# A change to a kernel

A Trainium2 kernel in raw Bass. Each change is traced through the code before it is run; then its result is given, and at the end why.

## The inputs

From the reference program:

~~~python
kernel_name = 'mk_prb_d1_jaxref_r4_78d7f6'
_drawn_inputs = setup_inputs
def setup_inputs(seed: int=0):
    np.random.seed(seed)
    _w = jnp.asarray
    def _L0_attn_setup():
        import jax, jax.numpy as jnp
        import numpy as np
        D_MODEL = 256
        D_STATE = 16
        D_CONV = 4
        EXPAND = 2
        D_INNER = D_MODEL * EXPAND
        B_SZ = 2
        SEQ = 1024
        key = jax.random.key(seed)
        ks = jax.random.split(key, 11)
        rn = lambda i, shape, scale=1.0: jax.random.normal(ks[i], shape, jnp.float32) * scale
        return {'x': rn(0, (B_SZ, SEQ, D_MODEL)), 'W_in': rn(1, (D_MODEL, D_INNER), D_MODEL ** (-0.5)), 'b_in': rn(2, (D_INNER,), 0.01), 'conv_w': rn(3, (D_INNER, 1, D_CONV), 0.1), 'conv_b': rn(4, (D_INNER,), 0.01), 'A': rn(5, (D_STATE, D_STATE), 0.1), 'Bp': rn(6, (D_STATE,)), 'Cp': rn(7, (D_STATE,)), 'Dp': rn(8, (1,)), 'W_out': rn(9, (D_INNER, D_MODEL), D_INNER ** (-0.5)), 'b_out': rn(10, (D_MODEL,), 0.01)}
    _L0_attn_in = _L0_attn_setup()
    def _L0_ffn_setup():
        import jax, jax.numpy as jnp
        import numpy as np
        NUM_HEADS = 16
        TOP_K = 2
        key = jax.random.key(seed)
        ks = jax.random.split(key, 5)
        B, S, D, E = (4, 512, 256, 8)
        scale = 0.02
        return {'x': jax.random.normal(ks[0], (B, S, D), dtype=jnp.float32), 'W_qkv': jax.random.normal(ks[1], (D, 3 * D), dtype=jnp.float32) * scale, 'b_qkv': jnp.zeros((3 * D,), dtype=jnp.float32), 'W_gate': jax.random.normal(ks[2], (D, E), dtype=jnp.float32) * scale, 'b_gate': jnp.zeros((E,), dtype=jnp.float32), 'W_experts': jax.random.normal(ks[3], (E, D, D), dtype=jnp.float32) * scale, 'b_experts': jnp.zeros((E, D), dtype=jnp.float32)}
    _L0_ffn_in = _L0_ffn_setup()
    _d = {'L0_attn_x': _L0_attn_in['x'], 'L0_attn_W_in': _L0_attn_in['W_in'], 'L0_attn_b_in': _L0_attn_in['b_in'], 'L0_attn_conv_w': _L0_attn_in['conv_w'], 'L0_attn_conv_b': _L0_attn_in['conv_b'], 'L0_attn_A': _L0_attn_in['A'], 'L0_attn_Bp': _L0_attn_in['Bp'], 'L0_attn_Cp': _L0_attn_in['Cp'], 'L0_attn_Dp': _L0_attn_in['Dp'], 'L0_attn_W_out': _L0_attn_in['W_out'], 'L0_attn_b_out': _L0_attn_in['b_out'], 'L0_ffn_W_qkv': _L0_ffn_in['W_qkv'], 'L0_ffn_b_qkv': _L0_ffn_in['b_qkv'], 'L0_ffn_W_gate': _L0_ffn_in['W_gate'], 'L0_ffn_b_gate': _L0_ffn_in['b_gate'], 'L0_ffn_W_experts': _L0_ffn_in['W_experts'], 'L0_ffn_b_experts': _L0_ffn_in['b_experts']}
    _x0 = _d['L0_attn_x']
    _d['L0_attn_x'] = jax.random.normal(jax.random.fold_in(jax.random.key(seed), 1), (8, 512, 256), dtype=_x0.dtype)
    del _x0
    return _d
def setup_inputs(seed=0):
    import zlib
    import numpy as np
    out = dict(_drawn_inputs(seed))
    spreads = {'L0_ffn_b_qkv': (0.0, 0.1),
     'L0_ffn_b_gate': (0.0, 0.273),
     'L0_ffn_b_experts': (0.0, 0.361)}
    factors = {'L0_attn_b_in': 8.0, 'L0_attn_b_out': 6.082, 'L0_ffn_W_qkv': 4.433}
    for name, (base, spread) in spreads.items():
        noise = np.random.default_rng([zlib.crc32(name.encode()), seed]).standard_normal(out[name].shape)
        drawn = base * np.exp(spread * noise) if base else spread * noise
        out[name] = jnp.asarray(drawn.astype(out[name].dtype))
    for name, factor in factors.items():
        out[name] = (out[name] * factor).astype(out[name].dtype)
    return out
~~~

## The kernel

This version passes the check below. Parts that the changes do not touch are left out, as marked.

~~~python
from collections import namedtuple
from contextlib import ExitStack
import concourse.bass as bass
from concourse import mybir
F32 = mybir.dt.float32
F32R = mybir.dt.float32r
ALU = mybir.AluOpType
ACT = mybir.ActivationFunctionType
# ... lines 9 to 126 stand in the diff
        def sb(name, shape, dt=F32):
            return ctx.enter_context(nc.sbuf_tensor(name, shape, dt))
        def sem(name):
            return ctx.enter_context(nc.semaphore(name))
        def F(ap):
            return ap.bitcast(F32)
# ... lines 133 to 135 left out
        TB = ctx.enter_context(nc.psum_tensor("TB", [128, 2, 512], F32))
        qst = sb("qst", [128, 3, 2, 512], F32R)
        kst = sb("kst", [128, 3, 2, 512], F32R)
        Pt = sb("Pt", [128, NP, 2, 512])
        with ExitStack() as start:
# ... lines 141 to 143 left out
            halves = start.enter_context(nc.sbuf_tensor("halves", [128, 2, 256], F32R))
# ... lines 145 to 165 left out
        V = sb("V", [128, 2, 4, 16, 17])
        acc = sb("acc", [128, 3, 4, 256])
        xn = sb("xn", [128, 4, 256])
        xh = sb("xh", [128, 1024], F32R)
# ... lines 170 to 175 left out
        be = sb("be", [72, 256], F32R)
# ... lines 177 to 189 left out
        at = sb("at", [128, 256])
# ... lines 191 to 193 left out
        G = sb("G", [128, 6, 4, 8])
# ... lines 195 to 201 left out
        bhi = halves[32:42, 0, :]
        blo = halves[32:42, 1, :]
# ... lines 204 to 222 left out
        s_br, s_be = sem("bias_raw_in"), sem("be_in")
        s_out = sem("stored")
        s_S, s_ST, s_PV = sem("S_done"), sem("ST_done"), sem("PV_done")
# ... lines 226 to 229 left out
        s_ex, s_mh, s_ot = sem("exp_done"), sem("max_hi"), sem("ot_copied")
        s_xTh, s_V, s_qkh, s_zh = sem("xT_hi"), sem("V_copied"), sem("qk_hi"), sem("z_hi")
        s_th, s_yh, s_xh, s_mc = sem("tanh_done"), sem("y_hi"), sem("x_hi"), sem("mt_filled")
        s_pm0, s_Rh, s_bh = sem("decay_done"), sem("R_hi"), sem("b_hi")
        s_lo = [sem(f"w_lo{i}") for i in range(8)]
# ... lines 235 to 243 left out
        s_gate = {"DVE": sem("gate_vector"), "POOL": sem("gate_pool"), "ACT": sem("gate_scalar")}
        def kp_rows(w):
            return w.rearrange("(k p) n -> p k n", p=128)
        stages = [
            (Pt[:, 0, :, :], wqk, wqkh[:, :, :], wqkl[:, :, :], 1.0),
            (Pt[:, 1, :, :].rearrange("p a c -> p (a c)")[:, 0:528].rearrange("p (k n) -> p k n", k=2), wvg,
# ... lines 250 to 252 left out
            (Pt[:, 2, :, :], win, winh[:, :, :], winl[:, :, :], 1.0),
            (Pt[:, 3, :, :].rearrange("p a c -> p (a c)").rearrange("p (k n) -> p k n", k=4), wout, wouth[:, :, :], woutl[:, :, :], 0.5),
# ... lines 255 to 263 left out
        def full(kind, b, i):
            u = UNIT[kind, b, i]
            return s_full[u.bank], u.use
        def freed(kind, b, i):
            u = UNIT[kind, b, i]
            return s_free[u.bank], u.frees
# ... lines 270 to 276 stand in the diff
            return s_mr[g % 3], 64 * (g // 3 + 1)
        def x_loaded(b):
            return s_x[b % 3], 16 * (b // 3 if b % 3 == 0 else b // 3 + 1)
        block = ctx.enter_context(nc.Block())
        @block.tensor
        def _(e):
# ... lines 283 to 289 left out
            def unit(u):
                P, b, i = FB[u.bank], u.b, u.i
                if u.before is not None:
                    e.wait_ge(*bank_read(u.before))
                if u.kind == "X":
# ... lines 295 to 309 left out
                elif u.kind == "V":
                    if i == 0:
                        e.wait_ge(*freed("T", b, 1))
                        if b == 0:
                            e.wait_ge(s_lo[W_VG], 1)
# ... lines 315 to 317 left out
                elif u.kind == "Q":
                    half, w = divmod(i, 2)
                    if i == 0:
                        e.wait_ge(*freed("T", b, 1))
                        if b == 0:
                            e.wait_ge(s_lo[W_QK], 1)
# ... lines 324 to 337 left out
                elif u.kind == "Y":
                    if i == 0:
                        e.wait_ge(*freed("Z", b, 1))
# ... lines 341 to 383 left out
                ins.then_inc(s_full[u.bank], 1)
# ... lines 385 to 398 left out
            def score(t):
                g, a, jj = t // 8, t % 8 // 2, t % 2
                if t:
                    e.wait_ge(s_mx, t)
                if t % 8 == 0:
                    e.wait_ge(*stacked(g))
                for h in range(2):
                    rows = slice(64 * h, 64 * h + 48)
                    ins = e.matmul(SB[:, h, :], qst[rows, g % 3, jj, 128 * a:128 * a + 128], kst[rows, g % 3, jj, :],
                                   start=True, stop=True)
                ins.then_inc(s_S, 1)
            def turned(t):
                g, a, jj = t // 8, t % 8 // 2, t % 2
                if t:
                    e.wait_ge(s_ex, t)
                else:
                    e.wait_ge(s_kp, 1)
                if t % 8 == 0:
                    e.wait_ge(*max_rows(g))
                for h in range(2):
                    rows = slice(64 * h, 64 * h + 50)
                    ins = e.matmul(TB[:, h, :], kst[rows, g % 3, jj, 128 * a:128 * a + 128], qst[rows, g % 3, jj, :],
                                   start=True, stop=True)
                ins.then_inc(s_ST, 1)
            def values(m):
                g, a = m // 4, m % 4
                e.wait_ge(s_ex, 2 * m + 2)
                if a == 0:
                    if g:
                        e.wait_ge(s_ot, g)
                    else:
                        e.wait_ge(s_init, 1)
                        e.wait_ge(s_pc, 1)
                    if g % 4 == 0:
                        e.wait_ge(s_V, 4 * (g // 4) + 4)
                for j in range(4):
                    ins = e.matmul(OB[32 * j:32 * j + 17, :], V[:, g // 4 % 2, a, 4 * (g % 4) + j, :],
                                   Pt[:, (2 * m + j % 2) % NP, j // 2, :], start=(a == 0), stop=(a == 3))
                ins.then_inc(s_PV, 1)
            for s in range(9):
                krylov(s)
# ... lines 440 to 461 stand in the diff
            def split(w):
                stg, src, hi, lo, sc = stages[w]
                e.wait_ge(s_w[w], 16)
                e.activation(hi, stg, ACT.Copy, scale=sc).then_inc(s_hi[w], 1)
            def mt_copy(item, P, scale=None):
                if item >= NM:
                    e.wait_ge(s_mt, item - NM + 1)
                if scale is None:
                    return e.copy(mt[:, item % NM, :], P)
                return e.activation(mt[:, item % NM, :], P, ACT.Copy, scale=scale)
            def unit(u):
                P, b, i = FB[u.bank], u.b, u.i
                if u.kind in "PYG" or u.kind == "Z" and i == 0:
                    return
                e.wait_ge(s_full[u.bank], u.use)
                if u.kind == "X":
# ... lines 478 to 480 left out
                elif u.kind == "T":
                    if b == 1:
                        e.wait_ge(s_lo[W_E2 if i == 0 else W_E3], 1)
                    e.copy(xTh[b % 2][:, i, :], P[:, :]).then_inc(s_xTh, 1)
                elif u.kind == "V":
                    if b >= 2 and i == 0:
                        e.wait_ge(s_PV, 16 * (b - 1))
                    e.copy(V[:, b % 2, i, :, 0:16], P[:, 0:256].rearrange("p (h d) -> p h d", h=16)).then_inc(s_V, 1)
# ... lines 489 to 498 left out
                elif u.kind == "Z":
                    e.wait_ge(*full("Z", b, 0))
                    for f in range(2):
                        e.copy(zh[:, f, :], FB[UNIT["Z", b, f].bank][:, :]).then_inc(s_zh, 1)
                elif u.kind == "C":
                    if b:
                        e.wait_ge(*full("O", b - 1, 1))
                    e.copy(cT[:, :], P[0:72, :]).then_inc(s_free[u.bank], 1)
                elif u.kind == "M":
# ... lines 508 to 510 left out
                    for k in range(2):
                        c = 2 * e2 + k
                        mt_copy(u.item + k, P[:, 256 * k:256 * k + 256], cpad[:, b % 2, a, c:c + 1]).then_inc(s_mc, 1)
                elif u.kind == "O":
                    for k in range(2):
                        mt_copy(u.item + k, P[:, 256 * k:256 * k + 256]).then_inc(s_mc, 1)
                elif u.kind == "B":
                    if i == 0:
                        e.wait_ge(s_lo[W_E0], 1)
                        e.wait_ge(s_lo[W_E1], 1)
                    e.copy(Bt[:, i, :], P[:, :]).then_inc(s_free[u.bank], 1)
            def tanh(b, d):
                n = 4 * b + d
                e.wait_ge(*freed("Y", b, d))
                if n:
                    e.wait_ge(s_yl, n)
                else:
                    e.wait_ge(*full("B", 0, 3))
                e.activation(th[:, :], ys[:, d % 2, :], ACT.Tanh, scale=0.5).then_inc(s_th, 1)
            def y_hi(b, d):
                e.wait_ge(s_y, 4 * b + d + 1)
                if b:
                    e.wait_ge(*full("O", b - 1, d // 2 * 2 + 1))
                elif d == 0:
                    e.wait_ge(*full("B", 0, 3))
                e.copy(yh[:, d, :], th[:, :]).then_inc(s_yh, 1)
            def x_hi(b, a):
                e.wait_ge(s_xn, 4 * b + a + 1)
                if b and a == 0:
                    e.wait_ge(*full("Y", b - 1, 3))
                e.copy(xhn[:, a, :], xn[:, a, :]).then_inc(s_xh, 1)
            def krylov(s):
                P = TB[:, s % 2, :]
                m = 1 << s
                e.wait_ge(s_kx, s + 1)
# ... lines 546 to 566 stand in the diff
            e.dma_start(stages[W_QK][0], kp_rows(wqk)).then_inc(s_w[W_QK], 16)
            e.dma_start(stages[W_VG][0], kp_rows(wvg)).then_inc(s_w[W_VG], 16)
            e.wait_ge(s_c[C_A], 16)
            e.wait_ge(s_c[C_AT], 16)
# ... lines 571 to 575 left out
            e.wait_ge(s_id, 3)
            e.copy(kp[:, 256:768], TB[0:1, 1, :]).then_inc(s_kp, 1)
            e.wait_ge(s_kp, 1)
            e.wait_ge(s_c[C_DP], 16)
# ... lines 580 to 598 stand in the diff
                        e.wait_ge(*full("P", (g - 1) // 4, g - 1))
                    else:
# ... lines 601 to 619 stand in the diff
                stg, src, hi, lo, sc = stages[w]
                e.wait_ge(s_hi[w], 1)
                if w == W_OUT:
                    for a in range(4):
                        e.scalar_tensor_tensor(out=lo[:, a, :], in0=stg[:, a, :], scalar=sc, in1=F(hi)[:, a, :],
                                               op0=ALU.mult, op1=ALU.subtract).then_inc(s_lo[w], 1)
                else:
                    e.tensor_tensor(lo, stg, F(hi), ALU.subtract).then_inc(s_lo[w], 1)
            def conv(b, d, taps):
                u = UNIT["Y", b, d]
                P, y, n = FB[u.bank], ys[:, d % 2, :], 4 * b + d
                for s in taps:
                    if s == 0:
                        e.wait_ge(s_full[u.bank], u.use)
                        if n >= 2:
                            e.wait_ge(s_y, n - 1)
                        else:
                            e.wait_ge(*full("G", 0, 0))
                            e.wait_ge(s_Rl, 1)
                            e.wait_ge(*freed("B", 0, d))
                            if n == 0:
                                e.wait_ge(s_c[C_CW], 16)
                        if b == 0 and d >= 2:
                            e.wait_ge(*freed("B", 0, d))
                        ins = e.scalar_tensor_tensor(out=y, in0=P[:, :], scalar=cwc[:, d, 3:4], in1=Bt[:, d, :],
                                                     op0=ALU.mult, op1=ALU.add)
                    else:
                        e.wait_ge(s_cv, 3 * n + s)
                        ins = e.scalar_tensor_tensor(out=y[:, s:512], in0=P[:, 0:512 - s], scalar=cwc[:, d, 3 - s:4 - s],
                                                     in1=y[:, s:512], op0=ALU.mult, op1=ALU.add)
                    ins.then_inc(s_free[u.bank] if s == 3 else s_cv, 1)
            def unit(u):
                P, b, i = FB[u.bank], u.b, u.i
                if u.kind == "X":
                    e.wait_ge(s_mh, i + 1)
                    ins = e.tensor_tensor(ml[:, :], P[0:16, 0:128], F(mh[:, :]), ALU.subtract)
                elif u.kind == "P":
                    return normalise(i)
                elif u.kind == "T":
                    e.wait_ge(s_xTh, 2 * b + i + 1)
                    ins = e.tensor_tensor(xTl[b % 2][:, i, :], P[:, :], F(xTh[b % 2][:, i, :]), ALU.subtract)
                elif u.kind == "V":
                    e.wait_ge(s_V, 4 * b + i + 1)
                    if i == 0:
                        if b:
                            e.wait_ge(*gate_done(b - 1, "c"))
                        else:
                            e.wait_ge(s_c[C_BG], 16)
                    ins = e.tensor_tensor(G[:, 0, i, :], P[:, 256:264], bgb[:, :], ALU.add)
                elif u.kind == "Q":
                    half, w = divmod(i, 2)
                    m = 2 * w + half
                    e.wait_ge(s_qkh, 4 * b + i + 1)
                    ins = e.scalar_tensor_tensor(out=qkl[:, w, :], in0=P[:, :], scalar=bq[:, m:m + 1],
                                                 in1=F(qkh[:, w, :]), op0=ALU.add, op1=ALU.subtract)
                elif u.kind == "Z" and i == 1:
                    for f in range(2):
                        v = UNIT["Z", b, f]
                        e.wait_ge(s_zh, 2 * b + f + 1)
                        e.tensor_tensor(zl[:, f, :], FB[v.bank][:, :], F(zh[:, f, :]),
# ... lines 680 to 686 stand in the diff
                    ins = e.tensor_copy(srow[:, 3:515], P[0:1, :])
                else:
                    return
                ins.then_inc(s_free[u.bank], 1)
            def normalise(g):
                u = UNIT["P", g // 4, g]
                O4 = FB[u.bank][:, :].rearrange("p (a c) -> p a c", c=32)
                e.wait_ge(s_full[u.bank], u.use)
# ... lines 695 to 700 left out
                e.tensor_tensor(at[:, :].rearrange("p (a c) -> p a c", c=16), O4[:, :, 0:16],
                                rc[:, :].unsqueeze(2).to_broadcast([128, 16, 16]),
                                ALU.mult).then_inc(s_free[u.bank], 1)
            def gate(b, name):
                def bc(v):
                    return v.unsqueeze(2).to_broadcast([128, 4, 8])
                def after(*names):
                    for k in names:
                        e.wait_ge(*gate_done(b, k))
                src = 2 if name in ("x0", "q0") else 0
                if name == "m":
                    for a in range(4):
                        e.wait_ge(*freed("V", b, a))
# ... lines 714 to 736 left out
                else:
# ... lines 738 to 740 left out
                    ins = e.tensor_tensor(cst[:, :, 20:28], cpad[:, b % 2, :, :], F(cst[:, :, 0:8]), ALU.subtract)
                ins.then_inc(s_gate["DVE"], 1)
            def layer_norm(b, k):
                if 0 <= k < 4:
                    if b:
                        e.wait_ge(*x_loaded(b))
                        e.wait_ge(s_xn, 4 * (b - 1) + k + 1)
                    else:
                        e.wait_ge(s_x0[k], 16)
                    e.bn_stats(st6[:, k, :], acc[:, b % 3, k, :]).then_inc(s_bn, 1)
                    e.wait_ge(s_bn, 4 * b + k + 1)
                    e.bn_aggr(mv[:, k, :], st6[:, k, :]).then_inc(s_ag, 1)
                if k == 3:
                    e.wait_ge(s_ag, 4 * b + 4)
                    e.tensor_scalar(ve[:, :], mv[:, :, 1], 1e-5, None, ALU.add).then_inc(s_ve, 1)
                if 5 <= k < 9:
                    a = k - 5
                    if a == 0:
                        e.wait_ge(s_rs, b + 1)
                        if b:
                            e.wait_ge(s_xl, 4 * b)
# ... lines 762 to 780 stand in the diff
                e.wait_ge(s_S, t + 1)
                if t % 8 == 0 and g >= 2:
                    e.wait_ge(*full("X", (g - 2) // 4, g - 2))
                e.tensor_reduce(mx[:, g % 2, 0:2, 4 * jj + a], SB[:, :, :], AX.X, ALU.max).then_inc(s_mx, 1)
            e.memset(OB[:, :], 0.0).then_inc(s_init, 1)
            e.memset(F(cst[:, :, :]), 0.0).then_inc(s_init, 1)
            e.memset(F(be[:, :]), 0.0).then_inc(s_init, 1)
            e.wait_ge(s_init, 2)
            e.memset(F(cst[:, :, 0:28]), 1.0).then_inc(s_init, 1)
            e.memset(mx[:, :, :, :], 0.0).then_inc(s_init, 1)
            e.memset(srow[:, 0:3], 0.0).then_inc(s_init, 1)
# ... lines 792 to 821 stand in the diff
            def acc_settled(b, a):
                if (b, a) in last:
                    e.wait_ge(*last[b, a])
                else:
                    e.wait_ge(s_xn, 4 * b + a + 1)
            def grow(item, b, a):
                e.wait_ge(s_mc, item + 1)
                acc_settled(b, a)
                v = acc[:, b % 3, a, :]
                e.tensor_tensor(v, v, mt[:, item % NM, :], ALU.add).then_inc(s_mt, 1)
                last[b, a] = s_mt, item + 1
            def add_attention(g):
# ... lines 834 to 838 left out
                e.tensor_tensor(v, v, at[:, :].rearrange("p (a c) -> p a c", a=4), ALU.add).then_inc(s_ad, 1)
                for a in range(4):
                    last[b, a] = s_ad, g + 1
            def gate(b, name):
# ... lines 843 to 857 left out
                elif name == "t":
                    e.wait_ge(*gate_done(b, "k1"))
                    ins = e.tensor_tensor(G[:, 1, :, :], G[:, 4, :, :], G[:, 5, :, :], ALU.add)
                elif name == "c":
                    e.wait_ge(*gate_done(b, "t"))
                    if b >= 2:
                        e.wait_ge(s_mc, UNIT["M", b - 2, 15].item + 2)
                    if b:
                        e.wait_ge(*full("C", b - 1, 0))
# ... lines 867 to 872 left out
                ins.then_inc(s_gate["POOL"], 1)
            def split(w):
                stg, src, hi, lo, sc = stages[w]
                e.wait_ge(s_hi[w], 1)
                e.tensor_tensor(lo, stg, F(hi), ALU.subtract).then_inc(s_lo[w], 1)
            def unit(u):
                if u.kind in "MO":
                    for k in range(2):
                        grow(u.item + k, u.b, u.i % 4 if u.kind == "M" else 2 * (u.i % 2) + k)
                elif u.kind == "P":
                    add_attention(u.i)
# ... lines 884 to 891 left out
            for r in range(3):
                for h in range(2):
# ... lines 894 to 898 left out
                    e.memset(F(kst[64 * h + 32:64 * h + 64, r, :, :]), -1.0).then_inc(s_pad, 1)
# ... lines 900 to 902 left out
            e.memset(V[:, :, :, :, 16:17], 1.0).then_inc(s_pc, 1)
            e.memset(onesf, 1.0).then_inc(s_pc, 1)
            e.wait_ge(s_kp, 2)
            e.dma_start(kd[:, 0:768], kp).then_inc(s_kd, 16)
            e.wait_ge(s_kd, 16)
            e.dma_start(bass.AP(rd.tensor, 0, [[897, 128], [1, 767]]),
# ... lines 909 to 931 stand in the diff
                        e.wait_ge(s_be, 48)
                    e.tensor_tensor(yl[:, d, :], th[:, :], F(yh[:, d, :]), ALU.subtract).then_inc(s_yl, 1)
        @block.sync
        def _(e):
# ... lines 936 to 941 left out
            def stack(g):
                r, p = g % 3, 64 * (g % 2)
                b, half = g // 4, g % 4 // 2
                for i in (0, 1):
                    e.wait_ge(*freed("Q", b, 2 * half + i))
                if g >= 3:
                    e.wait_ge(s_ST, 8 * (g - 2))
                else:
                    e.wait_ge(s_pad, 2 * g + 2)
                for h in range(2):
                    src = slice(p + 32 * h, p + 32 * h + 32)
                    for k, (q_part, k_part) in enumerate(((qkh, qkh), (qkh, qkl), (qkl, qkh))):
                        dst = slice(64 * h + 16 * k, 64 * h + 16 * k + 16)
                        e.dma_start(F(qst[dst, r, :, :]), F(q_part[src, 0, :])).then_inc(s_st[r], 16)
                        e.dma_start(F(kst[dst, r, :, :]), F(k_part[src, 1, :])).then_inc(s_st[r], 16)
            def max_row(g):
                e.wait_ge(*freed("X", g // 4, g))
                for h in range(2):
                    for k, m in enumerate((mh, ml)):
                        row = slice(64 * h + 48 + k, 64 * h + 49 + k)
                        e.dma_start(F(qst[row, g % 3, :, :]), F(m[8 * h:8 * h + 8, :])).then_inc(s_mr[g % 3], 16)
            def store(b):
                e.wait_ge(s_ad, 4 * b + 4)
                e.wait_ge(s_mt, max(UNIT["O", b, 3].item, UNIT["M", b, 15].item) + 2)
# ... lines 966 to 975 left out
            for part, src in ((slice(32, 40), bexp), (slice(40, 41), bout), (slice(41, 42), bv)):
                e.dma_start(tiny[part, 2, 0:256], src).then_inc(s_br, 16)
            stack(0)
            stack(1)
            for w in (W_IN, W_E2, W_E3, W_OUT):
# ... lines 981 to 1004 stand in the diff
                        e.wait_ge(s_out, 16 * b + 16)
                        load_x(b + 3)
            e.wait_ge(s_out, 16 * NB)
def kernel(**inputs):
# ... lines 1009 to 1012 left out
    t = {k: _np.ascontiguousarray(v) for k, v in inputs.items()}
# ... lines 1014 to 1017 left out
    lay = {
        "x": t["L0_attn_x"],
        "wqk": heads(wqkv[:, 0:512]),
        "bqk": heads(bqkv[0:512]).reshape(4, 128).T,
# ... lines 1022 to 1041 left out
    for name, a in lay.items():
        a = _np.ascontiguousarray(a)
        arrays[f"in_{name}"] = a
        args.append(nc.dram_tensor(f"in_{name}", a.shape, _mybir.dt.from_np(a.dtype), kind="ExternalInput").ap())
# ... lines 1046 to 1051 left out
~~~

## The check

Each version is built for the chip and then run in the instruction-level simulator with its race detector on. The run must end, and the outputs must be finite and agree with the reference within bounds. A version can fail by a data race, a semaphore race, a deadlock, NaN or inf, wrong values, a read of memory that it has not written, or a refusal by the build. The simulator fills memory that was never written with NaN and refuses most reads of bytes that still belong to an earlier tile.

## Change 1, to the kernel above

~~~diff
--- before.py
+++ after.py
@@ -9,118 +9,120 @@
 AX = mybir.AxisListType
 NB = 8
 NG = 4 * NB
-CYCLES = 4 * NG
-LAG = 5
-END = CYCLES + LAG + 3
+STEPS = 8 * NG
+LAG = 11
+END = STEPS + LAG + 5
 NP = 4
 NM = 4
-CYCLE_US = 5.1
+STEP_US = 3.1
 W_QK, W_VG, W_E0, W_E1, W_IN, W_OUT, W_E2, W_E3 = range(8)
 W_E = (W_E0, W_E1, W_E2, W_E3)
-Unit = namedtuple("Unit", "kind b i c read bank use frees item before")
+Unit = namedtuple("Unit", "kind b i t read bank use frees item before")
 COST = {"T": 0.45, "V": 0.75, "Q": 1.42, "Z": 2.05, "Y": 1.42, "C": 0.45, "M": 1.42, "O": 1.5, "G": 2.8, "B": 0.55,
         "X": 0.15, "P": 0.45}
-WANTED = {("T", i): -10 for i in range(2)}
-WANTED.update({("V", i): -8 for i in range(4)})
-WANTED.update({("Z", i): -7 for i in range(2)})
-WANTED.update({("Q", i): -6 if i < 2 else 1 for i in range(4)})
-WANTED.update({("Y", i): 2 * i - 4 for i in range(4)})
-WANTED.update({("M", i): i - 3 for i in range(16)})
-WANTED.update({("O", i): i // 2 * 4 + 2 for i in range(4)})
-WANTED.update({("C", 0): -3, ("G", 0): -5, ("B", 0): -5, ("B", 1): -5, ("B", 2): -5, ("B", 3): -5})
+WANTED = {("T", i): -20 for i in range(2)}
+WANTED.update({("V", i): -17 for i in range(4)})
+WANTED.update({("Z", i): -14 for i in range(2)})
+WANTED.update({("Q", i): -14 if i < 2 else 2 for i in range(4)})
+WANTED.update({("Y", i): 4 * i - 8 for i in range(4)})
+WANTED.update({("M", i): 2 * i - 7 for i in range(16)})
+WANTED.update({("O", i): i // 2 * 8 + 4 + i % 2 * 2 for i in range(4)})
+WANTED.update({("C", 0): -8, ("G", 0): -10, ("B", 0): -10, ("B", 1): -10, ("B", 2): -10, ("B", 3): -10})
 def plan():
-    cycles = {c: [] for c in range(-2, END + 1)}
-    at, xh, ln = {}, {0: 0}, {0: -1, 1: 2}
-    cycles[-1] = [(k, 0, i) for k, i in (("T", 0), ("T", 1), ("Q", 0), ("Q", 1), ("V", 0), ("V", 1), ("V", 2), ("V", 3))]
-    for u in cycles[-1]:
+    steps = {t: [] for t in range(-2, END + 1)}
+    at, xh, ln = {}, {0: 0}, {0: -1, 1: 4}
+    steps[-1] = [(k, 0, i) for k, i in (("T", 0), ("T", 1), ("Q", 0), ("Q", 1), ("V", 0), ("V", 1), ("V", 2), ("V", 3))]
+    for u in steps[-1]:
         at[u] = -1
     todo = [(k, b, i) for b in range(NB) for k, i in WANTED if b == 0 or k not in "GB"]
-    todo = sorted((u for u in todo if u not in at), key=lambda u: 16 * u[1] + WANTED[u[0], u[2]])
+    todo = sorted((u for u in todo if u not in at), key=lambda u: 32 * u[1] + WANTED[u[0], u[2]])
     def after(key, k):
         return at[key] + k if key in at else END
     def soonest(kind, b, i):
         if kind == "T":
-            return max([ln.get(b, END) + 4] + [after(("M", b - 2, n), 1) for n in range(16) if b >= 2])
+            return max([ln.get(b, END) + 5] + [after(("M", b - 2, n), 1) for n in range(16) if b >= 2])
         if kind == "V":
-            return max(after(("T", b, 1), 1), 16 * b - 9)
+            return max(after(("T", b, 1), 1), 32 * b - 18)
         if kind == "Q":
-            return max(after(("T", b, 1), 1), 16 * b - 7 if i < 2 else 16 * b + 1)
+            return max(after(("T", b, 1), 1), 32 * b - 13 if i < 2 else 32 * b + 3)
         if kind == "G":
-            return 2
+            return 3
         if kind == "B":
-            return after(("G", 0, 0), 2)
+            return after(("G", 0, 0), 3)
         if kind == "Z":
-            return max(xh[b] + 2, 3) if b in xh else END
+            return max(xh[b] + 3, 5) if b in xh else END
         if kind == "Y":
-            c = after(("Z", b, 1), 1) if i == 0 else after(("Y", b, i - 1), 2)
-            return max(c, after(("B", 0, 3), 1)) if b == 0 else c
+            t = after(("Z", b, 1), 1) if i == 0 else after(("Y", b, i - 1), 3)
+            return max(t, after(("B", 0, 3), 1)) if b == 0 else t
         if kind in "CM":
-            return after(("V", b, 3), 4)
-        return max(after(("Y", b, i // 2 * 2 + 1), 3), after(("C", b, 0), 1))
-    for c in range(END):
-        row = cycles[c]
-        spent = 0.9 if c < LAG else 1.3 if c >= CYCLES else 2.2
-        g, late = divmod(c - LAG - 5, 4)
-        if late == 0 and 0 <= g < NG:
+            return after(("V", b, 3), 8 if kind == "M" else 9)
+        return max(after(("Y", b, i // 2 * 2 + 1), 6), after(("C", b, 0), 1))
+    spent = 0.0
+    for t in range(END):
+        row = steps[t]
+        spent = min(spent, 0.0) + (STEP_US if t >= 32 else 3.7) - (0.9 if t < LAG else 0.5 if t >= STEPS else 0.95)
+        if t > LAG and (t - LAG) % 2 == 0 and t < STEPS + LAG + 2:
+            spent -= 1.05
+        g, rest = divmod(t - 8, 8)
+        if rest == 0 and 0 <= g < NG:
+            row.append(("X", g // 4, g))
+            spent -= COST["X"]
+        g, rest = divmod(t - LAG - 9, 8)
+        if rest == 0 and 0 <= g < NG:
             row.append(("P", g // 4, g))
-            spent += COST["P"]
-        while spent < CYCLE_US:
-            k = next((k for k, u in enumerate(todo) if soonest(*u) <= c), None)
+            spent -= COST["P"]
+        while spent > 0:
+            k = next((k for k, u in enumerate(todo) if soonest(*u) <= t), None)
             if k is None:
                 break
             u = todo.pop(k)
             row.append(u)
-            at[u] = c
-            spent += COST[u[0]]
+            at[u] = t
+            spent -= COST[u[0]]
             if u[0] == "Y" and u[2] == 3:
-                xh[u[1] + 1] = max(ln[u[1] + 1] + 3, c + 1)
-                ln[u[1] + 2] = max(16 * u[1] + 14, xh[u[1] + 1])
-        g, late = divmod(c - 3, 4)
-        if late == 0 and g < NG:
-            row.insert(max(len(row) - 1, 0), ("X", g // 4, g))
+                xh[u[1] + 1] = max(ln[u[1] + 1] + 5, t + 1)
+                ln[u[1] + 2] = max(32 * u[1] + 64 - 28, xh[u[1] + 1] + 1)
     assert not todo, todo
     for b in range(NB):
-        assert max(at["Q", b, 0], at["Q", b, 1]) < 16 * b - 1 + (b == 0)
-        assert max(at["Q", b, 2], at["Q", b, 3]) < 16 * b + 7
-        assert b == 0 or at["C", b - 1, 0] < at["V", b, 3] + 3
-        assert b < 2 or at["M", b - 2, 15] < at["V", b, 3] + 3
-        assert b == 0 or xh[b - 1] + 1 < ln[b] + 2 and at["T", b - 1, 1] < ln[b] + 2
+        assert max(at["Q", b, 0], at["Q", b, 1]) < 32 * b - 2 + 2 * (b == 0)
+        assert max(at["Q", b, 2], at["Q", b, 3]) < 32 * b + 14
+        assert b == 0 or at["C", b - 1, 0] < at["V", b, 3] + 6
+        assert b < 2 or at["M", b - 2, 15] < at["V", b, 3] + 6
+        assert b == 0 or xh[b - 1] + 3 < ln[b] + 5 and at["T", b - 1, 1] < ln[b] + 3
     units, n, item, uses, frees, held = {}, 0, 0, [0] * 3, [0] * 3, [None] * 3
-    for c, row in cycles.items():
-        units[c] = []
+    for t, row in steps.items():
+        units[t] = []
         for k, (kind, b, i) in enumerate(row):
             bank = n % 3
             n += 1
             uses[bank] += 1
             frees[bank] += kind not in "MO"
-            u = Unit(kind, b, i, c, c + (k == len(row) - 1), bank, uses[bank], frees[bank], item, held[bank])
+            u = Unit(kind, b, i, t, t + (k == len(row) - 1), bank, uses[bank], frees[bank], item, held[bank])
             item += 2 * (kind in "MO")
             held[bank] = u
-            units[c].append(u)
+            units[t].append(u)
     return units, xh, ln
 AT, XH, LN = plan()
 UNIT = {(u.kind, u.b, u.i): u for units in AT.values() for u in units}
-GATE = [("m", "DVE"), ("s", "POOL"), ("e", "ACT"), ("z", "DVE"), ("r", "DVE"), ("g", "POOL"), ("x0", "DVE"),
-        ("q0", "DVE"), ("w0", "POOL"), ("y0", "DVE"), ("k0", "DVE"), ("d", "DVE"), ("x1", "DVE"), ("q1", "DVE"),
-        ("w1", "POOL"), ("y1", "DVE"), ("k1", "DVE"), ("t", "POOL"), ("c", "POOL"), ("h0", "POOL"), ("h1", "POOL"),
-        ("l", "DVE")]
-GATE_PER_CYCLE = 8
-def gate_at(c, engine):
+GATE = [("m", "DVE", 0), ("s", "POOL", 0), ("e", "ACT", 1), ("z", "DVE", 2), ("r", "DVE", 2), ("g", "POOL", 2),
+        ("x0", "DVE", 3), ("q0", "DVE", 3), ("w0", "POOL", 3), ("y0", "DVE", 4), ("k0", "DVE", 4), ("d", "DVE", 4),
+        ("x1", "DVE", 4), ("q1", "DVE", 4), ("w1", "POOL", 4), ("y1", "DVE", 5), ("k1", "DVE", 5), ("t", "POOL", 5),
+        ("c", "POOL", 5), ("h0", "POOL", 5), ("h1", "POOL", 5), ("l", "DVE", 6)]
+ON = {name: on for name, on, _ in GATE}
+def gate_at(t, engine):
     for b in range(NB):
-        first = UNIT["V", b, 3].c + 1
-        for n, (name, on) in enumerate(GATE):
-            if on == engine and first + n // GATE_PER_CYCLE == c:
+        for name, on, late in GATE:
+            if on == engine and UNIT["V", b, 3].t + 1 + late == t:
                 yield b, name
-def early(c):
-    return AT[c - 1][-1:] if c - 1 in AT else []
-def late(c):
-    return AT[c][:-1] if c in AT else []
+def early(t):
+    return AT[t - 1][-1:] if t - 1 in AT else []
+def late(t):
+    return AT[t][:-1] if t in AT else []
 def gate_count(b, name):
-    on = dict(GATE)[name]
-    mine = [n for n, e in GATE if e == on]
+    mine = [n for n, on, _ in GATE if on == ON[name]]
     return b * len(mine) + mine.index(name) + 1
-def y_read(c):
-    return [(u.b, u.i) for u in early(c) + late(c) if u.kind == "Y"]
+def y_read(t):
+    return [(u.b, u.i) for u in early(t) + late(t) if u.kind == "Y"]
 def program(nc, x, wqk, bqk, wvg, bv, bg, win, bin_, cw, cwt, cb, A, AT_, Bp, Cp, Dp, wout, bout, wexp, bexp, out, kd, rd):
     ctx = ExitStack()
     with ctx:
@@ -270,7 +272,7 @@
         def bank_read(u):
             return (s_mc, u.item + 2) if u.kind in "MO" else (s_free[u.bank], u.frees)
         def gate_done(b, name):
-            return s_gate[dict(GATE)[name]], gate_count(b, name)
+            return s_gate[ON[name]], gate_count(b, name)
         def stacked(g):
             return s_st[g % 3], 192 * (g // 3 + 1)
         def max_rows(g):
@@ -440,22 +442,15 @@
             e.wait_ge(s_kv, 17)
             e.wait_ge(s_c[C_CP], 16)
             e.matmul(TB[0:1, 1, :], cpc[:, :], V0[:, :], start=True, stop=True).then_inc(s_kr, 1)
-            for c in range(-1, END):
-                rest = AT[c]
-                for k in range(2):
-                    if 0 <= c < CYCLES:
-                        score(2 * c + k)
-                    if LAG <= c < CYCLES + LAG:
-                        turned(2 * (c - LAG) + k)
-                    if k == 0:
-                        m = c - LAG - 1
-                        if 0 <= m < CYCLES:
-                            values(m)
-                        elif m < 0 <= c:
-                            for u in rest[:1]:
-                                unit(u)
-                            rest = rest[1:]
-                for u in rest:
+            for t in range(-1, END):
+                if 0 <= t < STEPS:
+                    score(t)
+                if LAG <= t < STEPS + LAG:
+                    turned(t - LAG)
+                m, odd = divmod(t - LAG - 2, 2)
+                if odd == 0 and 0 <= m < STEPS // 2:
+                    values(m)
+                for u in AT[t]:
                     unit(u)
         @block.scalar
         def _(e):
@@ -546,21 +541,24 @@
                 if s < 8:
                     e.copy(Pm[:, (s + 1) % 2, :], P[0:16, 256:288]).then_inc(s_kv, 1)
                 e.copy(V0[:, m:2 * m], P[0:16, 0:m]).then_inc(s_kv, 1)
-            def at_start(c):
-                if c == 0:
+            def at_start(t):
+                if t == 0:
                     split(W_E0)
-                elif c == 1:
+                elif t == 2:
                     e.wait_ge(s_rr, 16)
                     e.copy(Rh[:, :], Rraw).then_inc(s_Rh, 1)
+                elif t == 3:
                     split(W_E1)
-                elif c == 2:
+                elif t == 4:
                     split(W_IN)
+                elif t == 5:
                     split(W_E2)
-                elif c == 3:
+                elif t == 7:
                     split(W_E3)
-                elif c == 4:
+                elif t == 8:
                     e.wait_ge(s_br, 48)
                     e.copy(bhi, braw).then_inc(s_bh, 1)
+                elif t == 9:
                     split(W_OUT)
             for i in (C_A, C_AT, C_BP, C_CP, C_DP):
                 e.dma_start(*small[i]).then_inc(s_c[i], 16)
@@ -580,19 +578,20 @@
             e.activation(kp[:, 256:257], kp[:, 256:257], ACT.Identity, bias=dpc[:, :]).then_inc(s_kp, 1)
             split(W_QK)
             split(W_VG)
-            for c in range(-1, END + 1):
-                for u in early(c):
+            for t in range(-1, END + 1):
+                for u in early(t):
                     unit(u)
-                for t in (2 * (c - LAG), 2 * (c - LAG) + 1) if LAG <= c < CYCLES + LAG else ():
-                    e.wait_ge(s_ST, t + 1)
-                    if t >= NP:
-                        e.wait_ge(s_PV, (t - NP) // 2 + 1)
-                    elif t == 3:
+                T = t - LAG
+                if 0 <= T < STEPS:
+                    e.wait_ge(s_ST, T + 1)
+                    if T >= NP:
+                        e.wait_ge(s_PV, (T - NP) // 2 + 1)
+                    elif T == 3:
                         e.wait_ge(s_lo[W_OUT], 4)
                     else:
-                        e.wait_ge(s_lo[(W_QK, W_VG, W_IN)[t]], 1)
-                    e.activation(Pt[:, t % NP, :, :], TB[:, :, :], ACT.Exp, scale=0.25).then_inc(s_ex, 1)
-                g, rest = divmod(c - LAG - 4, 4)
+                        e.wait_ge(s_lo[(W_QK, W_VG, W_IN)[T]], 1)
+                    e.activation(Pt[:, T % NP, :, :], TB[:, :, :], ACT.Exp, scale=0.25).then_inc(s_ex, 1)
+                g, rest = divmod(t - LAG - 8, 8)
                 if rest == 0 and 0 <= g < NG:
                     e.wait_ge(s_PV, 4 * g + 4)
                     if g:
@@ -601,19 +600,19 @@
                         e.wait_ge(*full("G", 0, 0))
                         e.wait_ge(s_kr, 1)
                     e.copy(ot[:, :], OB[:, :]).then_inc(s_ot, 1)
-                for u in late(c):
+                for u in late(t):
                     unit(u)
-                for b, d in y_read(c - 1):
+                for b, d in y_read(t - 3):
+                    y_hi(b, d)
+                for b, d in y_read(t - 1):
                     tanh(b, d)
                 for b in range(NB):
-                    for a in {XH[b]: (0, 1), XH[b] + 1: (2, 3)}.get(c, ()):
-                        x_hi(b, a)
-                for b, name in gate_at(c, "ACT"):
+                    if 0 <= t - XH[b] < 4:
+                        x_hi(b, t - XH[b])
+                for b, name in gate_at(t, "ACT"):
                     e.wait_ge(*gate_done(b, "s"))
                     e.activation(G[:, 1, :, :], G[:, 0, :, :], ACT.Exp).then_inc(s_gate["ACT"], 1)
-                at_start(c)
-                for b, d in y_read(c - 1):
-                    y_hi(b, d)
+                at_start(t)
         @block.vector
         def _(e):
             def split(w):
@@ -680,7 +679,7 @@
                                         ALU.subtract).then_inc(s_free[v.bank], 1)
                     return
                 elif u.kind == "Y":
-                    return conv(b, i, (0, 1, 2, 3) if u.read == u.c else (0, 1))
+                    return conv(b, i, (0, 1, 2, 3) if u.read == u.t else (0, 1))
                 elif u.kind == "G":
                     e.wait_ge(s_full[u.bank], u.use)
                     e.wait_ge(s_init, 6)
@@ -762,19 +761,21 @@
                             e.wait_ge(*full("T", b - 1, 1))
                     e.tensor_scalar(xn[:, a, :], acc[:, b % 3, a, :], mv[:, a, 0:1], rs[:, a:a + 1], ALU.subtract,
                                     ALU.mult).then_inc(s_xn, 1)
-            def at_start(c):
-                if c == 0:
+            def at_start(t):
+                if t == 0:
                     split(W_E0)
+                elif t == 1:
                     e.wait_ge(s_bt, 48)
                     e.tensor_tensor(bwr[0:4, :], bwr[0:4, :], binr, ALU.mult).then_inc(s_bw, 1)
-                elif c == 1:
+                elif t == 2:
                     e.wait_ge(s_Rh, 1)
                     e.tensor_tensor(Rl[:, :], Rraw, F(Rh[:, :]), ALU.subtract).then_inc(s_Rl, 1)
-                elif c == 2:
+                elif t == 4:
                     split(W_IN)
-                elif c == 4:
+                elif t == 8:
                     e.wait_ge(s_bh, 1)
                     e.tensor_tensor(blo, braw, F(bhi), ALU.subtract).then_inc(s_bl, 1)
+                elif t == 9:
                     split(W_OUT)
             def largest(t):
                 g, a, jj = t // 8, t % 8 // 2, t % 2
@@ -792,30 +793,31 @@
             for k in range(9):
                 layer_norm(0, k)
             split(W_QK)
-            for c in range(-1, END + 1):
-                if 0 <= c < CYCLES:
-                    largest(2 * c)
-                for u in early(c):
+            for t in range(-1, END + 1):
+                if 0 <= t < STEPS:
+                    largest(t)
+                for u in early(t):
                     unit(u)
-                if 0 <= c < CYCLES:
-                    largest(2 * c + 1)
-                for u in early(c):
                     if u.kind == "Y":
                         conv(u.b, u.i, (2, 3))
-                for u in late(c):
+                for u in late(t):
                     unit(u)
-                    if c == -1 and (u.kind, u.i) == ("T", 1):
+                    if t == -1 and (u.kind, u.i) == ("T", 1):
                         split(W_VG)
-                for b, d in y_read(c - 1):
+                for b, d in y_read(t - 2):
                     e.wait_ge(s_th, 4 * b + d + 1)
                     e.scalar_tensor_tensor(out=th[:, :], in0=th[:, :], scalar=1.0, in1=ys[:, d % 2, :], op0=ALU.add,
                                            op1=ALU.mult).then_inc(s_y, 1)
-                for b, name in gate_at(c, "DVE"):
+                for b, name in gate_at(t, "DVE"):
                     gate(b, name)
                 for b in range(1, NB):
-                    for k in {0: (0, 1), 1: (2, 3), 2: (5, 6), 3: (7, 8)}.get(c - LN[b], ()):
-                        layer_norm(b, k)
-                at_start(c)
+                    if t - LN[b] in (0, 1):
+                        layer_norm(b, 2 * (t - LN[b]))
+                        layer_norm(b, 2 * (t - LN[b]) + 1)
+                    elif 3 <= t - LN[b] < 5:
+                        layer_norm(b, 2 * (t - LN[b]) - 1)
+                        layer_norm(b, 2 * (t - LN[b]))
+                at_start(t)
         @block.gpsimd
         def _(e):
             last = {}
@@ -909,23 +911,24 @@
                         bass.AP(kd.tensor, 1, [[0, 128], [1, 767]])).then_inc(s_rd, 16)
             e.wait_ge(s_rd, 16)
             e.dma_start(Rraw, rd[:, 127:767]).then_inc(s_rr, 16)
-            for c in range(-1, END + 1):
-                for u in early(c) + late(c):
+            for t in range(-1, END + 1):
+                for u in early(t) + late(t):
                     unit(u)
-                for b, name in gate_at(c, "POOL"):
+                for b, name in gate_at(t, "POOL"):
                     gate(b, name)
                 for b in range(1, NB):
-                    if c == LN[b] + 1:
+                    if t == LN[b] + 2:
                         e.wait_ge(s_ve, b + 1)
                         e.wait_ge(s_xn, 4 * b)
                         e.tensor_tensor(rs[:, :], ve[:, :], mhalf[:, :], ALU.pow).then_inc(s_rs, 1)
                 for b in range(NB):
-                    for a in {XH[b]: (0, 1), XH[b] + 1: (2, 3)}.get(c, ()):
+                    a = t - XH[b]
+                    if 0 <= a < 4:
                         e.wait_ge(s_xh, 4 * b + a + 1)
                         e.tensor_tensor(xln[:, a, :], xn[:, a, :], F(xhn[:, a, :]), ALU.subtract).then_inc(s_xl, 1)
-                if 1 <= c <= 3:
-                    split(W_E[c])
-                for b, d in y_read(c - 1):
+                if t in (3, 5, 7):
+                    split(W_E[t // 2])
+                for b, d in y_read(t - 3):
                     e.wait_ge(s_yh, 4 * b + d + 1)
                     if b == 0 and d < 2:
                         e.wait_ge(*full("B", 0, 3))
@@ -981,24 +984,24 @@
                 load_w(w)
             load_x(1)
             load_x(2)
-            for c in range(0, END + 2):
-                g, rest = divmod(c + 4, 4)
+            for t in range(0, END + 2):
+                g, rest = divmod(t + 4, 8)
                 if rest == 0 and 2 <= g < NG:
                     stack(g)
-                if c == 2:
+                if t == 4:
                     e.wait_ge(*freed("G", 0, 0))
                     e.wait_ge(s_kr, 1)
                     for k, shift in enumerate((0, 1, 2, 3, 3)):
                         e.dma_start(srs[k:k + 1, :], srow[:, shift:shift + 512]).then_inc(s_srs, 16)
-                if c == 5:
+                if t == 10:
                     e.wait_ge(s_bl, 1)
                     e.wait_ge(s_init, 3)
-                    for rows, src in ((slice(0, 10), bhi), (slice(10, 20), blo), (slice(20, 28), bhi[0:8, :])):
-                        e.dma_start(F(be[rows, :]), F(src)).then_inc(s_be, 16)
-                g, rest = divmod(c - 3, 4)
+                    for part, src in ((slice(0, 10), bhi), (slice(10, 20), blo), (slice(20, 28), bhi[0:8, :])):
+                        e.dma_start(F(be[part, :]), F(src)).then_inc(s_be, 16)
+                g, rest = divmod(t - 8, 8)
                 if rest == 0 and 0 <= g < NG:
                     max_row(g)
-                b, rest = divmod(c - 2 * LAG - 13, 16)
+                b, rest = divmod(t - LAG - 35, 32)
                 if rest == 0 and 0 <= b < NB:
                     store(b)
                     if b + 3 < NB:
~~~

### Trace

1. Diff hunks, in order.
- Plan: cycles of two score tiles become steps `t` of one. `LAG` is 11 and `END` is 128·2+16 = 272. New budgets; X is placed at t=8g+8 and P at t=8g+20.
- Gates get explicit lateness, and `ON` replaces `dict(GATE)`.
- PE loop: `score(t)`, `turned(t-11)`, `values(m)` at t=13+2m, then units.
- ACT: `at_start` is spread out. The order is exp, `ot` copy, late units, `y_hi` of `y_read(t-3)`, `tanh` of `y_read(t-1)`, one `x_hi`, gate e, `at_start`.
- DVE: one `largest` per step, Y product from `y_read(t-2)`, layer norm at LN+0,1,3,4.
- POOL: `rs` at LN+2, one x low part per step, splits at 3, 5, 7, `yl` from `y_read(t-3)`.
- SP: stack at 8g-4, max_row at 8g+8, store at 46+32b.

2. The main pipeline. PE `score(t)` waits `s_mx >= t`, met by DVE at step t-1. `turned(T)` runs at PE step T+11 and waits `s_ex >= T`, met at ACT step T+10. Exp T waits `(T-4)//2+1` PVs. For T=8 that is 3, so `values(2)`, at PE step 17, before ACT step 19. `values(3)` is at PE 19 and needs `s_ex` 8, from ACT step 18. The last is m=127 at step 267, inside END. No cycle; TB and `Pt` keep their counts.

3. Output tile. ACT copies `ot` at t=19+8g after `s_PV >= 4g+4`; the last of those values is at PE 19+8g. `values(4g+4)` at 21+8g waits `s_ot`, and P at 20+8g transposes the copy. The last P is at 268 and the last store at 46+224=270, below END+2. Closed.

4. Stacks. `stack(g)` at 8g-4 waits `s_ST >= 8(g-2)`, whose last `turned` is T=8g-17 at PE 8g-6. `max_row(g)` follows `stack(g+1)` on SP. `stack(g+1)` needs `turned` 8g-9 at PE 8g+2, group g-2, whose rows came from `max_row(g-2)` at SP step 8g-8. `max_row(g)` waits X, whose PE unit is at 8g+8; `turned(8g)` wants it at 8g+11. Rows 48 and 49 of slot g%3 are free because `stack(g)` already waited for group g-3. Closed.

5. The plan for block 0, by hand. t=3: budget 3.7-0.9 rounds just above 2.8, so G, then Q2. t=4: Q3. t=5: Z0, Z1. t=6: B0 to B2. t=7: B3, M0, M1. t=8: X, Y0, C, with M2 here or at 9 by rounding; both cases end t=9 at -0.04. t=10: M4, M5. t=11: Y1, M6. t=12: M7, M8. t=13: M9, T0(1). t=14: Y2, T1(1), M10. t=15: M11. t=16: X, V0 to V2. t=17: Y3, last, read at 18. So XH[1]=18 and LN[2]=36.

6. Is there a cycle over `th`? ACT `tanh` number n waits `s_yl >= n`. POOL issues that `yl` at step r+3, after its x low part, which waits `s_xh`; ACT issues `x_hi` after `tanh` in the same step. If two Y reads are exactly 2 apart and `x_hi` falls in the second's `tanh` step, ACT and POOL block each other. Spacing 3 permits this: the first Y last in its row, the second not last.

7. Tested on the plan. Block 0: Y2 read 14, Y3 read 18, `tanh` at 19 while `x_hi` is at 18 to 21; but `yl` of Y2 is at POOL step 17, before any x low part. Block 1, continuing: t=18: O0, O1; 19: V3, M12; 20: P, Q0, Q1; 21: Z0; 22: Z1; 23: O2; 24: O3, M13; 26: M15, Y0 (read 27); 29: Y1, M2 (read 29). Here the reads are 2 apart: `tanh` and `yl` meet at step 30. `x_hi` for XH[1] ended at 21, so POOL is not held. Y2 at 32 is read 33; Y3 at 37 is read 38. XH[2]=max(41,38)=41, and `tanh` is at 39.

8. Block 2: T at 41/42, V3 at 47, Z0 48, Z1 50, Q0 51, Q1 52, Y0 56 (read 57), Y1 59 (read 60), Y2 62 (read 62), again 2 apart; `tanh` at 63 is clear of `x_hi` (41 to 44). Y3 at 65, read 66; XH[3]=73. Per 32 steps supply is 16·3.25-2.4=49.6 and work 48.53, so Y3 does not drift late; overlap needs Y3 near 32b+7 or later. The cycle is not reached in traced blocks and is unlikely later.

9. Within-step order of the `y_hi`/`tanh` pair: when they meet at one step, `y_hi` comes first, so the older `th` is read before the new `tanh`. `yl` waits `s_yh`, and `tanh` waits `s_yl`, which orders both reads of `th`. The DVE product waits `s_th` from ACT a step earlier. Closed by `e.wait_ge(s_yl, n)`.

10. Gates: e (ACT, 1) waits s (POOL, 0); z is at DVE 2; g (POOL) waits r (DVE) in the same step; w0 at 3 feeds y0 at 4; k1 at DVE 5 feeds t at POOL 5; l is at DVE 6. C at V3+9 follows. DVE never waits for a later POOL step. M at V3+8 follows c at V3+6 (V3 being -1 in block 0 gives M at 7, c at 5).

11. Layer norm: offsets give k=0,1; 2,3; then 2·3-1=5,6; 2·4-1=7,8. All of 0 to 3 and 5 to 8 run. `rs` at LN+2 follows `s_ve` at LN+1. T is at LN+5 or later. The wait `s_xl >= 4b` needs XH[b-1]+3 by LN+3; LN[b] is at least XH[b-1]+1 for b of 2 and more (36 against 18), and 4 against 0 for b=1. Closed.

12. Banks. Unit n waits for n-3. Z0's bank is freed only when Z1 is read; Z0 at 48 and Z1 at 50 have nothing between, and Q0 takes the third bank. Y read early runs taps (0,1) then (2,3) at once, and only tap 3 increments `s_free`. `s_free` is raised by ACT and DVE, but PE's wait on `u.before` separates successive uses. V(2) at 46 waits `s_PV` 16, from PE step 43.

13. Startup. E1, E2, E3: ACT at 3, 5, 7, POOL `W_E[t // 2]` gives 1, 2, 3. W_IN is split at 4 before Y at 8; W_OUT at 9 before exp T=3 at 14, guarded by `s_lo`. `blo` at DVE 8, `be` DMAs at SP 10, `yl` number 0 at POOL 11 waits `s_be`. G's read at step 3 precedes the SP wait at 4. Q2 reuses `qkh` while `stack(4b+1)` is issued at SP 32b+4; ACT's wait there is left out, but that stack needs only PE step 32b+2, so Q2 at 32b+3 cannot block it.

14. Weighing. Stores: store(0) at 46 needs P(3) at 44 and M15 at 26; x(3) is needed at 68. No certain fault appears. The riskiest place is the reuse of single `th` with `x_hi` following `tanh`; `e.wait_ge(s_yl, n)` orders the data, and the plan's placements keep its wait from closing a cycle. Left-out waits on aliased start buffers are the remaining doubt. The forecast is a pass.

Verdict before the run: it passes the check (chance of passing: 78 in 100).

### Result

The version deadlocked.

~~~text
DeadlockException: Deadlock detected!
simulate(): machine quiescent with 12 timeline(s) still parked — deadlock:
  Core 0: DVE waits for ACT, ACT waits for PE, PE waits for DVE.
  Core 0: DVE is stuck at I-8402 (TensorTensor, kernel.py:654): max_hi (Sem157) is 13 and must be >= 14. ACT I-6241 (TensorCopy, kernel.py:475) would add 1, but comes 1 instruction after I-6240, where ACT is stuck; 18 more instructions would add to it.
  Core 0: ACT is stuck at I-6240 (EventSemaphore, just before kernel.py:475): bank_full0 (Sem140) is 60 and must be >= 61. PE I-2412 (Matmult, kernel.py:300) would add 1, but comes 1 instruction after I-2411, where PE is stuck; 61 more instructions would add to it.
  Core 0: PE is stuck at I-2411 (EventSemaphore, just before kernel.py:300): bank_free0 (Sem145) is 34 and must be >= 35. DVE I-8402 (TensorTensor, kernel.py:654) would add 1, but DVE is
~~~

## Trying a fix

DVE stands at the read of X 13 (`max_hi` 14). ACT waits for that X in bank 0, `bank_full0` 61, and PE, about to write it, waits for `bank_free0` 35; the message is cut after that. The wait is likely `bank_read(u.before)`. Units reach DVE in plan order, and only one kind frees late: `Z` 0 is released by the `Z` 1 branch. So the previous holder is a `Z` 0 whose `Z` 1 is planned after X 13. `plan` permits this: `Z` is ready at `xh[b] + 3`, 108 for block 4 if Y3 is punctual, but `V` sorts earlier and opens at `32 * b - 18`, 110. With the budget spent after `Z` 0, `V` units and X 13 at 112 can intervene. Step 12 checked block 2 only. A repair must keep each pair adjacent; placing both at once covers every block.

~~~diff
--- before.py
+++ after.py
@@ -80,4 +80,10 @@
             at[u] = t
             spent -= COST[u[0]]
+            if u[0] == "Z":
+                pair = ("Z", u[1], 1)
+                todo.remove(pair)
+                row.append(pair)
+                at[pair] = t
+                spent -= COST["Z"]
             if u[0] == "Y" and u[2] == 3:
                 xh[u[1] + 1] = max(ln[u[1] + 1] + 5, t + 1)
~~~

`Z` 0 sorts directly ahead of `Z` 1 and both have the same `soonest`, so `Z` 0 is always taken first and the pair is now consecutive in one row. They hold two banks, and no third unit can reuse the first before DVE frees it. The extra cost is carried as a negative `spent`. The plan shifts: V may move later, Y0 earlier, so an assertion or the `th` and `x_hi` cycle could now appear, though the margins look ample. Chance of passing: 75 in 100.

The patched version passed the check.

The pass confirms that pairing the Z units cures the wait cycle; the patched version was not run on a chip. "A repair must keep each pair adjacent" is too strong: with `bank = n % 3`, one unit may stand between them. The patch gives up that freedom, so an earlier-sorted `V` can no longer go between. Which units stood between was inferred, not printed by a run.

## Why change 1 failed

The deciding rule comes from the code's own waits: with `bank = n % 3`, Z1 has to be among the two units after Z0, because the third waits for Z0's bank, which is freed only at Z1. Before the change no line ensured this either; only the old placements kept the pair close enough. A chip would hang too: the Trainium skill's hang-debugging page counts an unsatisfiable set of semaphore waits as a hang cause.

The trace in hindsight. Step 12 went wrong. It stated the hazard, "Z0's bank is freed only when Z1 is read", and closed it with "Z0 at 48 and Z1 at 50 have nothing between". That placement of one block was taken for all eight.

Carrying the plan on to step 112, or asking for an assertion on the distance from Z0 to Z1, would likely have shown it: the asserts constrain Q, C, M, `xh` and T, but not Z.

Step 2's "No cycle" covered only the main pipeline. Step 14 ranked the reuse of `th` as riskiest and found no certain fault. The `th` cycle of step 6 did not stop the patched version, which leaves those lines alone.

To carry over. When a scheduler is retimed and one consumer releases two rotating buffers together, check for every block that the second producer comes before the first buffer's next use. A placement traced for some blocks does not prove it for the others.
